# A change to a kernel

A Trainium2 kernel in raw Bass. Each change is traced through the code before it is run; then its result is given, and at the end why.

## The inputs

From the reference program:

~~~python
kernel_name = 'mk_xattn_seq_d1_seqx_r4_bf79f8'
_drawn_inputs = setup_inputs
def setup_inputs(seed: int=0):
    np.random.seed(seed)
    _w = jnp.asarray
    def _rec_inputs():
        import jax
        import jax.numpy as jnp
        _rk = jax.random.key(seed)
        x = -0.000125 + 0.9999 * jax.random.normal(jax.random.fold_in(_rk, 1), (32, 112, 512), jnp.float32)
        _lenS = 112 - jax.random.randint(jax.random.fold_in(_rk, 7), (32,), 0, max(1, 112 // 4) + 1, jnp.int32)
        _lenS2 = 375 - jax.random.randint(jax.random.fold_in(_rk, 8), (32,), 0, max(1, 375 // 4) + 1, jnp.int32)
        _ctx_1024P = jax.random.normal(jax.random.fold_in(_rk, 11), (32, 16, 256), jnp.float32)
        _ctx_1024c = jax.random.dirichlet(jax.random.fold_in(_rk, 511), 0.3 * jnp.ones((16,), jnp.float32), (32, 375))
        _ctx_1024t = jnp.einsum('bsk,bkd->bsd', _ctx_1024c, _ctx_1024P)
        _ctx_1024t = _ctx_1024t * jax.lax.rsqrt(jnp.mean(jnp.square(_ctx_1024t)) + 1e-12) * 0.953939
        ctx_1024 = 4.13588e-05 + 0.999923 * (_ctx_1024t + 0.3 * jax.random.normal(jax.random.fold_in(_rk, 611), (32, 375, 256), jnp.float32))
        return (x, ctx_1024)
    x, ctx_1024 = _rec_inputs()
    def _L0_xattn_setup():
        import jax, jax.numpy as jnp
        import numpy as np
        EPS = 1e-06
        def _rmsnorm(x, w):
            var = jnp.mean(jnp.square(x), axis=-1, keepdims=True)
            return x * jax.lax.rsqrt(var + EPS) * w
        key = jax.random.key(seed)
        ks = jax.random.split(key, 6)
        B, N, M = (4, 1024, 512)
        d_model, memory_dim = (512, 256)
        hidden_states = jax.random.normal(ks[0], (B, N, d_model), dtype=jnp.float32)
        memory = jax.random.normal(ks[1], (B, M, memory_dim), dtype=jnp.float32)
        W_mem = jax.random.normal(ks[2], (d_model, memory_dim), dtype=jnp.float32) / np.sqrt(memory_dim)
        W_gate = jax.random.normal(ks[3], (d_model, 2 * d_model), dtype=jnp.float32) / np.sqrt(2 * d_model)
        b_gate = jax.random.normal(ks[4], (d_model,), dtype=jnp.float32) * 0.01
        norm_w = jnp.ones((d_model,), dtype=jnp.float32)
        return {'hidden_states': hidden_states, 'memory': memory, 'W_mem': W_mem, 'W_gate': W_gate, 'b_gate': b_gate, 'norm_w': norm_w}
    _L0_xattn_all = _L0_xattn_setup()
    _L0_xattn_in = {k: v for k, v in _L0_xattn_all.items() if k in ('W_mem', 'W_gate', 'b_gate', 'norm_w')}
    del _L0_xattn_all
    return {'x': x, 'ctx_1024': ctx_1024, 'L0_xattn_W_mem': _L0_xattn_in['W_mem'], 'L0_xattn_W_gate': _L0_xattn_in['W_gate'], 'L0_xattn_b_gate': _L0_xattn_in['b_gate'], 'L0_xattn_norm_w': _L0_xattn_in['norm_w']}
def setup_inputs(seed=0):
    import zlib
    import numpy as np
    out = dict(_drawn_inputs(seed))
    spreads = {'L0_xattn_norm_w': (1.0, 0.2)}
    factors = {'L0_xattn_b_gate': 50.561}
    for name, (base, spread) in spreads.items():
        noise = np.random.default_rng([zlib.crc32(name.encode()), seed]).standard_normal(out[name].shape)
        drawn = base * np.exp(spread * noise) if base else spread * noise
        out[name] = jnp.asarray(drawn.astype(out[name].dtype))
    for name, factor in factors.items():
        out[name] = (out[name] * factor).astype(out[name].dtype)
    return out
~~~

## The kernel

This version passes the check below. Parts that the changes do not touch are left out, as marked.

~~~python
from contextlib import ExitStack
import concourse.bass as bass
from concourse import mybir
F32 = mybir.dt.float32
F32R = mybir.dt.float32r
ACT = mybir.ActivationFunctionType
ALU = mybir.AluOpType
AX = mybir.AxisListType
P = 128
BATCHES, ROWS, D = 32, 112, 512
KEYS, E = 375, 256
EPS = 1e-6
GROUP = 8
GROUPS = BATCHES // GROUP
COLS = GROUP * ROWS
TILES = COLS // P
DC, EC = D // P, E // P
KC = -(-KEYS // P)
KPAD = KC * P
KEVEN = KEYS + KEYS % 2
UNITS = [(0, 256), (256, 320), (576, 320)]
PIECES = len(UNITS) * EC
WARM_UP = (5, 3)
SPLIT_AT = (4, 6, 7)
X_SLOTS = 4
def unit_of(batch):
    end = (batch + 1) * ROWS
    return next(u for u, (c, n) in enumerate(UNITS) if end <= c + n)
def last_tile_of(unit):
    c, n = UNITS[unit]
    return (c + n - 1) // P
def x_slot_use(g, t):
    slot = t % X_SLOTS
    a_group = len(range(slot, TILES, X_SLOTS))
    return a_group * g + t // X_SLOTS + 1
def y_slot_use(g, t):
    a_group = len(range(t % 2, TILES, 2))
    return a_group * g + t // 2
def build_gated_cross_attention(nc, x_d, xT_d, mem_d, memT_d, wm_d, wgT_d, b_d, nw_d, out_d):
    ctx = ExitStack()
    with ctx:
        def sb(name, shape, dt=F32):
            return ctx.enter_context(nc.sbuf_tensor(name, shape, dt))
        def pb(name, shape):
            return ctx.enter_context(nc.psum_tensor(name, shape, F32))
        def sem(name):
            return ctx.enter_context(nc.semaphore(name))
# ... lines 48 to 50 left out
        wmT_hi, wmT_lo = (sb(f"wmT_{s}", [P, EC, D], F32R) for s in ("hi", "lo"))
        wgx_hi, wgx_lo = (sb(f"wgx_{s}", [P, DC, D], F32R) for s in ("hi", "lo"))
# ... lines 53 to 56 left out
        norm_w = sb("norm_w", [P, D])
        xT_raw = sb("xT_raw", [P, DC, COLS])
        xT_hi, xT_lo = (sb(f"xT_{s}", [P, DC, COLS], F32R) for s in ("hi", "lo"))
# ... lines 60 to 68 left out
        x_rows = sb("x_rows", [P, X_SLOTS, D])
        work = sb("work", [P, 8, D])
        z, h, y = work[:, 0:2], work[:, 2:4], work[:, 4:6]
        u, squares = work[:, 6], work[:, 7]
        top = sb("top", [ROWS, 2])
        shift = sb("shift", [ROWS, 2])
        total = sb("total", [ROWS, 2])
        share = sb("share", [ROWS, 2])
        meansq = sb("meansq", [P, 2])
        guarded = sb("guarded", [P, 2])
        rstd = sb("rstd", [P, 2])
        minus_half = sb("minus_half", [P, 1])
        eps = sb("eps", [P, 1])
        wgc_raw = work[:, 0:DC]
        wgx_raw = x_rows
        q_ps = [pb(f"q_ps{i}", [P, D]) for i in range(2)]
        score_ps = pb("score_ps", [P, D])
        pT_ps = pb("pT_ps", [P, D])
        am_bank = pb("am_bank", [P, D])
        ctx_ps = pb("ctx_ps", [P, D])
        gate_ps = [pb(f"gate_ps{i}", [P, D]) for i in range(2)]
        wga_ps = [ctx_ps, gate_ps[1]]
        wmT_ps = [pT_ps, am_bank]
        scores = score_ps[0:ROWS, 0:KEVEN]
        probsT = pT_ps[:, 0:KC * ROWS].rearrange("p (c n) -> p c n", c=KC)
        am_ps = am_bank[0:ROWS, 0:E]
        amT_ps = am_bank[:, E:E + EC * ROWS].rearrange("p (c n) -> p c n", c=EC)
        wmT_done, vectors_loaded = sem("wmT_done"), sem("vectors_loaded")
        wm_loaded = [sem(f"wm_loaded{i}") for i in range(2)]
        wgx_loaded = [sem(f"wgx_loaded{i}") for i in range(2)]
# ... lines 99 to 103 left out
        wgx_hi_ready, wgx_lo_ready = sem("wgx_hi_ready"), sem("wgx_lo_ready")
# ... lines 105 to 112 left out
        y_stored = [sem(f"y_stored{i}") for i in range(2)]
# ... lines 114 to 122 left out
        gate_x_done, gate_done, ctx_done = sem("gate_x_done"), sem("gate_done"), sem("ctx_done")
        z_ready, tanh_ready, u_ready, h_ready = sem("z_ready"), sem("tanh_ready"), sem("u_ready"), sem("h_ready")
        meansq_ready, guarded_ready, rstd_ready = sem("meansq_ready"), sem("guarded_ready"), sem("rstd_ready")
        y_ready = sem("y_ready")
        block = ctx.enter_context(nc.Block())
        @block.sync
        def _(sp):
            def load_xT(g, unit):
                c, n = UNITS[unit]
                sp.dma_start(xT_raw[:, :, c:c + n], xT_d[g, :, :, c:c + n]).then_inc(xT_loaded[unit], 16)
            def load_memory(batch, slot):
                sp.dma_start(memT_raw[:, slot], memT_d[batch]).then_inc(memT_loaded[slot], 16)
                sp.dma_start(mem_raw[:, slot], mem_d[batch]).then_inc(mem_loaded[slot], 16)
            def load_memory_after(n, slot):
                sp.wait_ge(memT_lo_ready, n + 1)
                sp.wait_ge(mem_lo_ready, n + 1)
                load_memory(n + 2, slot)
            def load_x(tile, slot):
                sp.dma_start(x_rows[:, slot], x_d[tile]).then_inc(x_loaded[slot], 16)
            def load_wgx(i):
                sp.dma_start(wgx_raw[:, half * i:half * (i + 1)],
                             wgT_d[:, half * i:half * (i + 1)]).then_inc(wgx_loaded[i], 16)
            c, n = UNITS[0]
            half = DC // 2
            sp.dma_start(wm_raw[:, 0:half], wm_d[:, 0:half]).then_inc(wm_loaded[0], 16)
            sp.dma_start(xT_raw[:, 0:half, c:c + n], xT_d[0, :, 0:half, c:c + n]).then_inc(x0_loaded, 16)
            sp.dma_start(wm_raw[:, half:DC], wm_d[:, half:DC]).then_inc(wm_loaded[1], 16)
            sp.dma_start(xT_raw[:, half:DC, c:c + n], xT_d[0, :, half:DC, c:c + n]).then_inc(xT_loaded[0], 16)
            for i in range(2):
                sp.dma_start(wgc_raw[:, half * i:half * (i + 1)],
                             wgT_d[:, DC + half * i:DC + half * (i + 1)]).then_inc(wgc_loaded[i], 16)
            sp.dma_start(memT_raw[:, 0], memT_d[0]).then_inc(memT_loaded[0], 16)
            load_xT(0, 1)
            load_wgx(0)
            sp.dma_start(mem_raw[:, 0], mem_d[0]).then_inc(mem_loaded[0], 16)
            load_xT(0, 2)
            load_wgx(1)
            load_memory(1, 1)
            load_memory_after(0, 0)
            sp.dma_start(b_gate[:], b_d.partition_broadcast(P)).then_inc(vectors_loaded, 16)
            sp.dma_start(norm_w[:], nw_d.partition_broadcast(P)).then_inc(vectors_loaded, 16)
            for slot in range(2):
                sp.sem_inc(y_stored[slot], 16)
            sp.wait_ge(wgx_lo_ready, DC)
            for t in range(X_SLOTS):
                load_x(t, t)
            def finish(g, t, last):
                sp.wait_ge(h_ready, TILES * g + t + 1)
                if t + X_SLOTS < TILES:
                    load_x(TILES * g + t + X_SLOTS, t % X_SLOTS)
                elif not last:
                    load_x(TILES * (g + 1) + t % X_SLOTS, t % X_SLOTS)
                sp.wait_ge(y_ready, TILES * g + t + 1)
                sp.dma_start(out_d[TILES * g + t], y[:, t % 2]).then_inc(y_stored[t % 2], 16)
            def group(g, last):
                for b in range(GROUP):
                    if not last or b + 3 < GROUP:
                        load_memory_after(GROUP * g + b + 1, (b + 1) % 2)
                    if not last and b in (1, 3, 5):
                        unit = b // 2
                        sp.wait_ge(xT_lo_ready, len(UNITS) * g + unit + 1)
                        load_xT(g + 1, unit)
                    if b >= 3:
                        finish(g, b - 3, last)
                finish(g, TILES - 2, last)
                finish(g, TILES - 1, last)
            with sp.Fori(0, GROUPS - 1) as g:
                group(g, False)
            group(GROUPS - 1, True)
            for slot in range(2):
                sp.wait_ge(y_stored[slot], 16 * (1 + y_slot_use(GROUPS, slot)))
        @block.tensor
        def _(pe):
            def product(out, lefts, rights, first=True, last=True):
                n = 3 * len(lefts)
                i = 0
                for (l_hi, l_lo), (r_hi, r_lo) in zip(lefts, rights):
                    for left, right in ((l_hi, r_hi), (l_hi, r_lo), (l_lo, r_hi)):
                        mm = pe.matmul(out, left, right, start=first and i == 0, stop=last and i == n - 1)
                        i += 1
                return mm
            WHOLE, OPEN, CLOSE = (True, True), (True, False), (False, True)
            def chunks_of(part, n):
                first, last = part
                return range(0 if first else n // 2, n if last else n // 2)
            def q_piece(g, unit, half, part=WHOLE):
                n = EC * unit + half
                if half == 0 and part[0]:
                    pe.wait_ge(xT_hi_ready, len(UNITS) * g + unit + 1)
                    pe.wait_ge(xT_lo_ready, len(UNITS) * g + unit + 1)
                if n >= 2 and part[0]:
                    pe.wait_ge(q_lo_ready, PIECES * g + n - 1)
                c, w = UNITS[unit]
                es = slice(half * P, (half + 1) * P)
                mm = product(q_ps[n % 2][:, 0:w],
                             [(wm_hi[:, i, es], wm_lo[:, i, es]) for i in chunks_of(part, DC)],
                             [(xT_hi[:, i, c:c + w], xT_lo[:, i, c:c + w]) for i in chunks_of(part, DC)], *part)
                if part[1]:
                    mm.then_inc(q_done, 1)
            def score(g, b):
                pe.wait_ge(q_lo_ready, PIECES * g + EC * (unit_of(b) + 1))
                pe.wait_ge(memT_hi_ready, GROUP * g + b + 1)
                pe.wait_ge(memT_lo_ready, GROUP * g + b + 1)
                cols = slice(b * ROWS, (b + 1) * ROWS)
                product(scores,
                        [(qT_hi[:, c, cols], qT_lo[:, c, cols]) for c in range(EC)],
                        [(memT_hi[:, b % 2, c], memT_lo[:, b % 2, c]) for c in range(EC)]).then_inc(scores_done, 1)
            def probs_turn(g, b):
                pe.wait_ge(probs_ready, GROUP * g + b + 1)
                for c in range(KC):
                    mm = pe.transpose(probsT[:, c], probs[:, b % 2, c * P:(c + 1) * P], ident[0:ROWS, 0:ROWS])
                mm.then_inc(pT_done, 1)
            def attend(g, b):
                pe.wait_ge(pT_lo_ready, GROUP * g + b + 1)
                pe.wait_ge(mem_hi_ready, GROUP * g + b + 1)
                pe.wait_ge(mem_lo_ready, GROUP * g + b + 1)
                if b > 0:
                    pe.wait_ge(amT_lo_ready, GROUP * g + b)
                product(am_ps,
                        [(pT_hi[:, b % 2, c], pT_lo[:, b % 2, c]) for c in range(KC)],
                        [(mem_hi[:, b % 2, c], mem_lo[:, b % 2, c]) for c in range(KC)]).then_inc(am_done, 1)
            def am_turn(g, b):
                pe.wait_ge(am_ready, GROUP * g + b + 1)
                for c in range(EC):
                    mm = pe.transpose(amT_ps[:, c], am[:, c * P:(c + 1) * P], ident[0:ROWS, 0:ROWS])
                mm.then_inc(amT_done, 1)
            def gate_x(g, t, part=WHOLE):
                pe.wait_ge(wgx_lo_ready, DC if part[1] else DC // 2)
                if t == 1:
                    pe.wait_ge(wga_lo_ready, EC)
                if t >= 2 and part[0]:
                    pe.wait_ge(z_ready, TILES * g + t - 1)
                cols = slice(t * P, (t + 1) * P)
                mm = product(gate_ps[t % 2][:],
                             [(xT_hi[:, i, cols], xT_lo[:, i, cols]) for i in chunks_of(part, DC)],
                             [(wgx_hi[:, i], wgx_lo[:, i]) for i in chunks_of(part, DC)], part[0], False)
                if part[1]:
                    mm.then_inc(gate_x_done, 1)
            def am_columns(t, part=WHOLE):
                cols = slice(t * P, (t + 1) * P)
                return [(amT_hi[:, c, cols], amT_lo[:, c, cols]) for c in chunks_of(part, EC)]
            def gate_am(g, t):
                pe.wait_ge(amT_lo_ready, GROUP * g + t + 2)
                product(gate_ps[t % 2][:], am_columns(t),
                        [(wga_hi[:, c], wga_lo[:, c]) for c in range(EC)], first=False).then_inc(gate_done, 1)
            def context(g, t, part=WHOLE):
                pe.wait_ge(wmT_lo_ready, EC)
                if t > 0 and part[0]:
                    pe.wait_ge(u_ready, TILES * g + t)
                mm = product(ctx_ps[:], am_columns(t, part),
                             [(wmT_hi[:, c], wmT_lo[:, c]) for c in chunks_of(part, EC)], *part)
                if part[1]:
                    mm.then_inc(ctx_done, 1)
            def fillers(g, b):
                if b == 0:
                    return ([(q_piece, 1, 1)], [(gate_x, 0, OPEN)], [(q_piece, 2, 0, OPEN)])
                if b == 1:
                    return ([(q_piece, 2, 0, CLOSE), (gate_x, 0, CLOSE)], [(gate_x, 1, OPEN)], [(q_piece, 2, 1, OPEN)])
                gates = [(q_piece, 2, 1, CLOSE), (gate_x, 1, CLOSE)] if b == 2 else [(gate_x, b - 1)]
                return (gates, [(gate_am, b - 2)], [(context, b - 2, OPEN if b == GROUP - 1 else WHOLE)])
            def group(g, last):
                for b in range(GROUP):
                    after_scores, after_probs, after_am = fillers(g, b)
                    if b > 0:
                        score(g, b)
                    for what, *which in after_scores:
                        what(g, *which)
                    probs_turn(g, b)
                    for what, *which in after_probs:
                        what(g, *which)
                    attend(g, b)
                    for what, *which in after_am:
                        what(g, *which)
                    am_turn(g, b)
                context(g, TILES - 2, CLOSE)
                if not last:
                    q_piece(g + 1, 0, 0)
                gate_am(g, TILES - 1)
                context(g, TILES - 1)
                if not last:
                    q_piece(g + 1, 0, 1)
                    q_piece(g + 1, 1, 0)
                    score(g + 1, 0)
            def warm_up(products):
                for _ in range(products):
                    pe.matmul(score_ps[:], zeros[:, 0:P], zeros[:], start=True, stop=True)
            def turn_wm(half):
                pe.wait_ge(wm_loaded[half], 16)
                for c in range(EC):
                    for i in range(half * DC // 2, (half + 1) * DC // 2):
                        mm = pe.transpose(wmT_ps[c][:, i * P:(i + 1) * P], wm_raw[:, i, c * P:(c + 1) * P], ident[:])
                mm.then_inc(wmT_done, 1)
            pe.wait_ge(zeros_ready, 1)
            warm_up(WARM_UP[0])
            pe.wait_ge(ident_ready, 1)
            turn_wm(0)
            warm_up(WARM_UP[1])
            pe.wait_ge(wm_lo_ready, 1)
            pe.wait_ge(x0_lo_ready, 1)
            c, n = UNITS[0]
            product(q_ps[0][:, 0:n], [(wm_hi[:, i, 0:P], wm_lo[:, i, 0:P]) for i in chunks_of(OPEN, DC)],
                    [(xT_hi[:, i, c:c + n], xT_lo[:, i, c:c + n]) for i in chunks_of(OPEN, DC)], *OPEN)
            turn_wm(1)
            pe.wait_ge(wm_lo_ready, 2)
            pe.wait_ge(xT_lo_ready, 1)
            q_piece(0, 0, 0, CLOSE)
            q_piece(0, 0, 1)
            for c in range(EC):
                for i in range(DC):
# ... lines 332 to 334 left out
                    mm = product(wga_ps[c][:], [(wm_hi[:, i, es], wm_lo[:, i, es])], [(wgc_hi[:, i], wgc_lo[:, i])],
                                 i == 0, i == DC - 1)
                mm.then_inc(wga_done, 1)
            score(0, 0)
            q_piece(0, 1, 0)
# ... lines 340 to 343 left out
        def _(act):
            def high(out, in_):
                return act.activation(out, in_, ACT.Copy)
            def split_xT(g, unit):
                c, n = UNITS[unit]
                act.wait_ge(xT_loaded[unit], 16 * (g + 1))
                high(xT_hi[:, :, c:c + n], xT_raw[:, :, c:c + n]).then_inc(xT_hi_ready, 1)
            def split_memT(g, b):
                act.wait_ge(memT_loaded[b % 2], 16 * (GROUP // 2 * g + b // 2 + 1))
                high(memT_hi[:, b % 2], memT_raw[:, b % 2]).then_inc(memT_hi_ready, 1)
            def split_mem(g, b):
                act.wait_ge(mem_loaded[b % 2], 16 * (GROUP // 2 * g + b // 2 + 1))
                high(mem_hi[:, b % 2], mem_raw[:, b % 2]).then_inc(mem_hi_ready, 1)
            def q_high(g, unit, half):
                c, w = UNITS[unit]
                n = EC * unit + half
                act.wait_ge(q_done, PIECES * g + n + 1)
                high(qT_hi[:, half, c:c + w], q_ps[n % 2][:, 0:w]).then_inc(q_hi_ready, 1)
            def exponentials(g, b):
                act.wait_ge(shift_ready, GROUP * g + b + 1)
                act.activation(probs[:, b % 2, 0:KEYS], scores[:, 0:KEYS], ACT.Exp,
                               bias=shift[:, b % 2:b % 2 + 1], scale=D ** -0.5,
                               accum_out=total[:, b % 2:b % 2 + 1]).then_inc(probs_ready, 1)
            def square(g, t):
                act.wait_ge(h_ready, TILES * g + t + 1)
                act.activation(squares, h[:, t % 2], ACT.Square, scale=D ** -0.5,
                               accum_out=meansq[:, t % 2:t % 2 + 1]).then_inc(meansq_ready, 1)
            def tanh(g, t):
                act.wait_ge(z_ready, TILES * g + t + 1)
                act.activation(z[:, t % 2], z[:, t % 2], ACT.Tanh, scale=0.5).then_inc(tanh_ready, 1)
            half = DC // 2
            c, n = UNITS[0]
            act.wait_ge(wm_loaded[0], 16)
            high(wm_hi[:, 0:half], wm_raw[:, 0:half]).then_inc(wm_hi_ready, 1)
            act.wait_ge(x0_loaded, 16)
            high(xT_hi[:, 0:half, c:c + n], xT_raw[:, 0:half, c:c + n]).then_inc(x0_hi_ready, 1)
            act.wait_ge(wm_loaded[1], 16)
            high(wm_hi[:, half:DC], wm_raw[:, half:DC]).then_inc(wm_hi_ready, 1)
            act.wait_ge(xT_loaded[0], 16)
            high(xT_hi[:, half:DC, c:c + n], xT_raw[:, half:DC, c:c + n]).then_inc(xT_hi_ready, 1)
            def wga_high(c):
                act.wait_ge(wga_done, c + 1)
                high(wga_hi[:, c], wga_ps[c][:]).then_inc(wga_hi_ready, 1)
            def wgx_high(i):
                act.wait_ge(wgx_loaded[i // half], 16)
                high(wgx_hi[:, i], wgx_raw[:, i]).then_inc(wgx_hi_ready, 1)
            for i in range(DC):
                act.wait_ge(wgc_loaded[i // half], 16)
                high(wgc_hi[:, i], wgc_raw[:, i]).then_inc(wgc_hi_ready, 1)
                if i == half - 1:
                    q_high(0, 0, 0)
            q_high(0, 0, 1)
            act.wait_ge(wmT_done, 2)
            for c in range(EC):
                high(wmT_hi[:, c], wmT_ps[c][:]).then_inc(wmT_hi_ready, 1)
            split_memT(0, 0)
            split_xT(0, 1)
# ... lines 401 to 408 left out
            for i in range(half, DC):
                wgx_high(i)
            act.wait_ge(padding_ready, 1)
            def group(g, last):
                for b in range(GROUP):
                    ahead = not last or b + 1 < GROUP
                    after = (g, b + 1) if b + 1 < GROUP else (g + 1, 0)
                    if b > 0 and ahead:
                        split_memT(*after)
                    if b > 0:
                        exponentials(g, b)
                    if b > 0 and ahead:
                        split_mem(*after)
                    if b >= 3:
                        square(g, b - 3)
                    if b in (1, 2):
                        q_high(g, 2, b - 1)
                    act.wait_ge(pT_done, GROUP * g + b + 1)
                    high(pT_hi[:, b % 2], probsT).then_inc(pT_hi_ready, 1)
                    if b == 0:
                        split_memT(*after)
                        q_high(g, 1, 1)
                        split_mem(*after)
                    if not last and b in SPLIT_AT:
                        unit = SPLIT_AT.index(b)
                        act.wait_ge(gate_x_done, TILES * g + last_tile_of(unit) + 1)
                        split_xT(g + 1, unit)
                    act.wait_ge(share_ready, GROUP * g + b + 1)
                    act.wait_ge(am_done, GROUP * g + b + 1)
                    act.activation(am[:], am_ps, ACT.Copy,
                                   scale=share[:, b % 2:b % 2 + 1]).then_inc(am_ready, 1)
                    if b >= 2:
                        tanh(g, b - 2)
                    act.wait_ge(amT_done, GROUP * g + b + 1)
                    high(amT_hi[:, :, b * ROWS:(b + 1) * ROWS], amT_ps).then_inc(amT_hi_ready, 1)
                square(g, TILES - 2)
                if not last:
                    q_high(g + 1, 0, 0)
                tanh(g, TILES - 1)
                if not last:
                    q_high(g + 1, 0, 1)
                square(g, TILES - 1)
                if not last:
                    q_high(g + 1, 1, 0)
                    exponentials(g + 1, 0)
            with act.Fori(0, GROUPS - 1) as g:
                group(g, False)
            group(GROUPS - 1, True)
        @block.vector
        def _(dve):
            def low(out, in_, high):
                return dve.tensor_tensor(out, in_, high.bitcast(F32), ALU.subtract)
            def q_low(g, unit, half):
                c, w = UNITS[unit]
                n = EC * unit + half
                dve.wait_ge(q_hi_ready, PIECES * g + n + 1)
                low(qT_lo[:, half, c:c + w], q_ps[n % 2][:, 0:w],
                    qT_hi[:, half, c:c + w]).then_inc(q_lo_ready, 1)
            def maximum(g, b):
                s = slice(b % 2, b % 2 + 1)
                dve.wait_ge(scores_done, GROUP * g + b + 1)
                dve.tensor_reduce(top[:, s], scores[:, 0:KEYS], AX.X, ALU.max).then_inc(top_ready, 1)
                dve.wait_ge(top_ready, GROUP * g + b + 1)
                dve.tensor_scalar(shift[:, s], top[:, s], -D ** -0.5, None, ALU.mult).then_inc(shift_ready, 1)
            def shares(g, b):
                s = slice(b % 2, b % 2 + 1)
                dve.wait_ge(probs_ready, GROUP * g + b + 1)
                dve.reciprocal(share[:, s], total[:, s]).then_inc(share_ready, 1)
            def pT_low(g, b):
                dve.wait_ge(pT_hi_ready, GROUP * g + b + 1)
                low(pT_lo[:, b % 2], probsT, pT_hi[:, b % 2]).then_inc(pT_lo_ready, 1)
            def amT_low(g, b):
                cols = slice(b * ROWS, (b + 1) * ROWS)
                dve.wait_ge(amT_hi_ready, GROUP * g + b + 1)
                low(amT_lo[:, :, cols], amT_ps, amT_hi[:, :, cols]).then_inc(amT_lo_ready, 1)
            def add_bias(g, t):
                dve.wait_ge(vectors_loaded, 32)
                dve.wait_ge(gate_done, TILES * g + t + 1)
                dve.tensor_tensor(z[:, t % 2], gate_ps[t % 2][:], b_gate[:], ALU.add).then_inc(z_ready, 1)
            def gate_context(g, t):
                dve.wait_ge(tanh_ready, TILES * g + t + 1)
                dve.wait_ge(ctx_done, TILES * g + t + 1)
                dve.scalar_tensor_tensor(out=u, in0=z[:, t % 2], scalar=1.0, in1=ctx_ps[:],
                                         op0=ALU.add, op1=ALU.mult).then_inc(u_ready, 1)
            def fuse(g, t):
                dve.wait_ge(x_loaded[t % X_SLOTS], 16 * x_slot_use(g, t))
                dve.wait_ge(u_ready, TILES * g + t + 1)
                dve.scalar_tensor_tensor(out=h[:, t % 2], in0=u, scalar=0.5, in1=x_rows[:, t % X_SLOTS],
                                         op0=ALU.mult, op1=ALU.add).then_inc(h_ready, 1)
            def norm(g, t):
                dve.wait_ge(rstd_ready, TILES * g + t + 1)
                dve.wait_ge(y_stored[t % 2], 16 * (y_slot_use(g, t) + 1))
                dve.scalar_tensor_tensor(out=y[:, t % 2], in0=h[:, t % 2], scalar=rstd[:, t % 2:t % 2 + 1],
                                         in1=norm_w[:], op0=ALU.mult, op1=ALU.mult).then_inc(y_ready, 1)
            dve.memset(zeros[:], 0.0).then_inc(zeros_ready, 1)
            dve.memset(probs[:, :, KEYS:KPAD], 0.0).then_inc(padding_ready, 1)
            dve.memset(minus_half[:], -0.5).then_inc(constants_ready, 1)
            dve.memset(eps[:], EPS).then_inc(constants_ready, 1)
            half = DC // 2
            c, n = UNITS[0]
# ... lines 509 to 511 left out
            low(xT_lo[:, 0:half, c:c + n], xT_raw[:, 0:half, c:c + n],
                xT_hi[:, 0:half, c:c + n]).then_inc(x0_lo_ready, 1)
            dve.wait_ge(wm_hi_ready, 2)
            low(wm_lo[:, half:DC], wm_raw[:, half:DC], wm_hi[:, half:DC]).then_inc(wm_lo_ready, 1)
            dve.wait_ge(xT_hi_ready, 1)
            low(xT_lo[:, half:DC, c:c + n], xT_raw[:, half:DC, c:c + n],
                xT_hi[:, half:DC, c:c + n]).then_inc(xT_lo_ready, 1)
            def wmT_low(c):
                dve.wait_ge(wmT_hi_ready, c + 1)
                low(wmT_lo[:, c], wmT_ps[c][:], wmT_hi[:, c]).then_inc(wmT_lo_ready, 1)
            def wga_low(c):
                dve.wait_ge(wga_hi_ready, c + 1)
                low(wga_lo[:, c], wga_ps[c][:], wga_hi[:, c]).then_inc(wga_lo_ready, 1)
            def wgx_low(i):
                dve.wait_ge(wgx_hi_ready, i + 1)
                low(wgx_lo[:, i], wgx_raw[:, i], wgx_hi[:, i]).then_inc(wgx_lo_ready, 1)
            for i in range(DC):
                dve.wait_ge(wgc_hi_ready, i + 1)
# ... lines 530 to 536 left out
            dve.wait_ge(xT_hi_ready, 2)
            low(xT_lo[:, :, c:c + n], xT_raw[:, :, c:c + n], xT_hi[:, :, c:c + n]).then_inc(xT_lo_ready, 1)
            wga_low(0)
            for i in range(half):
# ... lines 541 to 546 left out
            def group(g, last):
                for b in range(GROUP):
                    if b >= 3:
                        gate_context(g, b - 3)
                    if b >= 1:
                        amT_low(g, b - 1)
                    if b > 0:
                        maximum(g, b)
                    if b >= 3:
                        fuse(g, b - 3)
                    shares(g, b)
                    pT_low(g, b)
                    if b == 0:
                        q_low(g, 1, 1)
                    if b in (1, 2):
                        q_low(g, 2, b - 1)
                    if b >= 2:
                        add_bias(g, b - 2)
                    if b >= 3:
                        norm(g, b - 3)
                amT_low(g, GROUP - 1)
                gate_context(g, TILES - 2)
                fuse(g, TILES - 2)
                if not last:
                    q_low(g + 1, 0, 0)
                add_bias(g, TILES - 1)
                norm(g, TILES - 2)
                gate_context(g, TILES - 1)
                fuse(g, TILES - 1)
                if not last:
                    q_low(g + 1, 0, 1)
                    maximum(g + 1, 0)
                    q_low(g + 1, 1, 0)
                norm(g, TILES - 1)
            with dve.Fori(0, GROUPS - 1) as g:
                group(g, False)
            group(GROUPS - 1, True)
        @block.gpsimd
        def _(pool):
            def low(out, in_, high):
                return pool.tensor_tensor(out, in_, high.bitcast(F32), ALU.subtract)
            def split_xT(g, unit):
                c, n = UNITS[unit]
                pool.wait_ge(xT_hi_ready, len(UNITS) * g + unit + 1)
                low(xT_lo[:, :, c:c + n], xT_raw[:, :, c:c + n], xT_hi[:, :, c:c + n]).then_inc(xT_lo_ready, 1)
            def split_memT(g, b):
                pool.wait_ge(memT_hi_ready, GROUP * g + b + 1)
                low(memT_lo[:, b % 2], memT_raw[:, b % 2], memT_hi[:, b % 2]).then_inc(memT_lo_ready, 1)
            def split_mem(g, b):
                pool.wait_ge(mem_hi_ready, GROUP * g + b + 1)
                low(mem_lo[:, b % 2], mem_raw[:, b % 2], mem_hi[:, b % 2]).then_inc(mem_lo_ready, 1)
            def inverse_rms(g, t):
                s = slice(t % 2, t % 2 + 1)
                pool.wait_ge(meansq_ready, TILES * g + t + 1)
                pool.tensor_tensor(guarded[:, s], meansq[:, s], eps[:], ALU.add).then_inc(guarded_ready, 1)
                pool.wait_ge(guarded_ready, TILES * g + t + 1)
                pool.tensor_tensor(rstd[:, s], guarded[:, s], minus_half[:], ALU.pow).then_inc(rstd_ready, 1)
            pool.memset(ident[:], 0.0).then_inc(blank_ready, 1)
            pool.wait_ge(blank_ready, 1)
            pool.affine_select(out=ident[:], in_=ident[:], compare_op=ALU.not_equal, fill=1.0, base=0,
                               pattern=[[-1, P]], channel_multiplier=1).then_inc(ident_ready, 1)
            pool.wait_ge(constants_ready, 2)
            split_memT(0, 0)
            split_mem(0, 0)
            pool.wait_ge(xT_lo_ready, 2)
            split_xT(0, 2)
            def group(g, last):
                for b in range(GROUP):
                    ahead = not last or b + 1 < GROUP
                    after = (g, b + 1) if b + 1 < GROUP else (g + 1, 0)
                    if ahead:
                        split_memT(*after)
                    if b >= 3:
                        inverse_rms(g, b - 3)
                    if ahead:
                        split_mem(*after)
                    if not last and b in SPLIT_AT:
                        split_xT(g + 1, SPLIT_AT.index(b))
                inverse_rms(g, TILES - 2)
                inverse_rms(g, TILES - 1)
            with pool.Fori(0, GROUPS - 1) as g:
                group(g, False)
            group(GROUPS - 1, True)
def kernel(x, ctx_1024, L0_xattn_W_mem, L0_xattn_W_gate, L0_xattn_b_gate, L0_xattn_norm_w):
    import numpy as np
    import concourse.bacc as bacc
    from concourse.bass_utils import run_bass_kernel_spmd
    x, memory, w_mem, w_gate, b_gate, norm_w = (
        np.asarray(a) for a in (x, ctx_1024, L0_xattn_W_mem, L0_xattn_W_gate, L0_xattn_b_gate, L0_xattn_norm_w))
    def chunked(a):
        *lead, rows, n = a.shape
        return np.ascontiguousarray(np.swapaxes(a.reshape(*lead, rows // P, P, n), -3, -2))
    def padded(a, axis, size):
        width = [(0, 0)] * a.ndim
        width[axis] = (0, size - a.shape[axis])
        return np.pad(a, width)
    arrays = {
        "x": np.ascontiguousarray(x.reshape(GROUPS * TILES, P, D)),
        "xT": chunked(np.swapaxes(x.reshape(GROUPS, COLS, D), 1, 2)),
        "mem": chunked(padded(memory, 1, KPAD)),
        "memT": chunked(padded(np.swapaxes(memory, 1, 2), 2, KEVEN)),
        "wm": chunked(w_mem),
        "wgT": chunked(w_gate.T),
        "b": np.ascontiguousarray(b_gate),
        "nw": np.ascontiguousarray(norm_w),
    }
    nc = bacc.Bacc("TRN2", target_bir_lowering=False, num_devices=1)
    args = [nc.dram_tensor(f"in_{n}", a.shape, F32, kind="ExternalInput").ap() for n, a in arrays.items()]
    out = nc.dram_tensor("out", (GROUPS * TILES, P, D), F32, kind="ExternalOutput").ap()
    build_gated_cross_attention(nc, *args, out)
    r = run_bass_kernel_spmd(nc, [{f"in_{n}": a for n, a in arrays.items()}], core_ids=[0])
    return r.results[0]["out"].reshape(BATCHES, ROWS, D)
~~~

## The check

Each version is built for the chip and then run in the instruction-level simulator with its race detector on. The run must end, and the outputs must be finite and agree with the reference within bounds. A version can fail by a data race, a semaphore race, a deadlock, NaN or inf, wrong values, a read of memory that it has not written, or a refusal by the build. The simulator fills memory that was never written with NaN and refuses most reads of bytes that still belong to an earlier tile. The race detector takes semaphore waits and drains, with what follows from them, as order. Queue order serves between TensorE's matmuls and transposes, except in the row-tile case below; on another engine it does not order a compute instruction's write after an earlier compute instruction's read, whatever the distance. It also counts as data races, when nothing orders them, two engines on one PSUM bank and 32-partition quadrant, reads included; two matmuls from different row tiles of one tiling mode into one bank and quadrant; and two Pool instructions in which different Q7 cores both read or both write the same 16 partitions, the cores being counted from each operand's start partition. A wait on an engine's compute instruction covers its earlier compute instructions. Most reads of SBUF or PSUM bytes last written under another tensor's name are refused, padding included.

## Change 1, to the kernel above

~~~diff
--- before.py
+++ after.py
@@ -20,8 +20,10 @@
 KEVEN = KEYS + KEYS % 2
 UNITS = [(0, 256), (256, 320), (576, 320)]
 PIECES = len(UNITS) * EC
-WARM_UP = (5, 3)
+WARM_UP = (6, 2)
 SPLIT_AT = (4, 6, 7)
+ALL = slice(0, D)
+HALVES = [slice(0, D // 2), slice(D // 2, D)]
 X_SLOTS = 4
 def unit_of(batch):
     end = (batch + 1) * ROWS
@@ -29,6 +31,7 @@
 def last_tile_of(unit):
     c, n = UNITS[unit]
     return (c + n - 1) // P
+LAST_SLOT = (TILES - 1) % 2
 def x_slot_use(g, t):
     slot = t % X_SLOTS
     a_group = len(range(slot, TILES, X_SLOTS))
@@ -74,8 +77,8 @@
         shift = sb("shift", [ROWS, 2])
         total = sb("total", [ROWS, 2])
         share = sb("share", [ROWS, 2])
-        meansq = sb("meansq", [P, 2])
-        guarded = sb("guarded", [P, 2])
+        meansq = sb("meansq", [P, 4])
+        guarded = sb("guarded", [P, 4])
         rstd = sb("rstd", [P, 2])
         minus_half = sb("minus_half", [P, 1])
         eps = sb("eps", [P, 1])
@@ -89,6 +92,7 @@
         gate_ps = [pb(f"gate_ps{i}", [P, D]) for i in range(2)]
         wga_ps = [ctx_ps, gate_ps[1]]
         wmT_ps = [pT_ps, am_bank]
+        late_ps = [ctx_ps, gate_ps[LAST_SLOT - 1]]
         scores = score_ps[0:ROWS, 0:KEVEN]
         probsT = pT_ps[:, 0:KC * ROWS].rearrange("p (c n) -> p c n", c=KC)
         am_ps = am_bank[0:ROWS, 0:E]
@@ -185,12 +189,16 @@
                     if b >= 3:
                         finish(g, b - 3, last)
                 finish(g, TILES - 2, last)
-                finish(g, TILES - 1, last)
+                if not last:
+                    finish(g, TILES - 1, last)
             with sp.Fori(0, GROUPS - 1) as g:
                 group(g, False)
             group(GROUPS - 1, True)
+            for i, cols in enumerate(HALVES):
+                sp.wait_ge(y_ready, TILES * GROUPS + i)
+                sp.dma_start(out_d[TILES * GROUPS - 1][:, cols], y[:, LAST_SLOT, cols]).then_inc(y_stored[LAST_SLOT], 16)
             for slot in range(2):
-                sp.wait_ge(y_stored[slot], 16 * (1 + y_slot_use(GROUPS, slot)))
+                sp.wait_ge(y_stored[slot], 16 * (1 + y_slot_use(GROUPS, slot) + (slot == LAST_SLOT)))
         @block.tensor
         def _(pe):
             def product(out, lefts, rights, first=True, last=True):
@@ -201,23 +209,22 @@
                         mm = pe.matmul(out, left, right, start=first and i == 0, stop=last and i == n - 1)
                         i += 1
                 return mm
-            WHOLE, OPEN, CLOSE = (True, True), (True, False), (False, True)
+            WHOLE, OPEN, CLOSE = (0, 4), (0, 2), (2, 4)
             def chunks_of(part, n):
-                first, last = part
-                return range(0 if first else n // 2, n if last else n // 2)
+                return range(part[0] * n // 4, part[1] * n // 4)
             def q_piece(g, unit, half, part=WHOLE):
                 n = EC * unit + half
-                if half == 0 and part[0]:
+                if half == 0 and part[0] == 0:
                     pe.wait_ge(xT_hi_ready, len(UNITS) * g + unit + 1)
                     pe.wait_ge(xT_lo_ready, len(UNITS) * g + unit + 1)
-                if n >= 2 and part[0]:
+                if n >= 2 and part[0] == 0:
                     pe.wait_ge(q_lo_ready, PIECES * g + n - 1)
                 c, w = UNITS[unit]
                 es = slice(half * P, (half + 1) * P)
                 mm = product(q_ps[n % 2][:, 0:w],
                              [(wm_hi[:, i, es], wm_lo[:, i, es]) for i in chunks_of(part, DC)],
-                             [(xT_hi[:, i, c:c + w], xT_lo[:, i, c:c + w]) for i in chunks_of(part, DC)], *part)
-                if part[1]:
+                             [(xT_hi[:, i, c:c + w], xT_lo[:, i, c:c + w]) for i in chunks_of(part, DC)], part[0] == 0, part[1] == 4)
+                if part[1] == 4:
                     mm.then_inc(q_done, 1)
             def score(g, b):
                 pe.wait_ge(q_lo_ready, PIECES * g + EC * (unit_of(b) + 1))
@@ -247,16 +254,16 @@
                     mm = pe.transpose(amT_ps[:, c], am[:, c * P:(c + 1) * P], ident[0:ROWS, 0:ROWS])
                 mm.then_inc(amT_done, 1)
             def gate_x(g, t, part=WHOLE):
-                pe.wait_ge(wgx_lo_ready, DC if part[1] else DC // 2)
+                pe.wait_ge(wgx_lo_ready, part[1] * DC // 4)
                 if t == 1:
                     pe.wait_ge(wga_lo_ready, EC)
-                if t >= 2 and part[0]:
+                if t >= 2 and part[0] == 0:
                     pe.wait_ge(z_ready, TILES * g + t - 1)
                 cols = slice(t * P, (t + 1) * P)
                 mm = product(gate_ps[t % 2][:],
                              [(xT_hi[:, i, cols], xT_lo[:, i, cols]) for i in chunks_of(part, DC)],
-                             [(wgx_hi[:, i], wgx_lo[:, i]) for i in chunks_of(part, DC)], part[0], False)
-                if part[1]:
+                             [(wgx_hi[:, i], wgx_lo[:, i]) for i in chunks_of(part, DC)], part[0] == 0, False)
+                if part[1] == 4:
                     mm.then_inc(gate_x_done, 1)
             def am_columns(t, part=WHOLE):
                 cols = slice(t * P, (t + 1) * P)
@@ -265,24 +272,27 @@
                 pe.wait_ge(amT_lo_ready, GROUP * g + t + 2)
                 product(gate_ps[t % 2][:], am_columns(t),
                         [(wga_hi[:, c], wga_lo[:, c]) for c in range(EC)], first=False).then_inc(gate_done, 1)
-            def context(g, t, part=WHOLE):
+            def context(g, t, part=WHOLE, cols=ALL, bank=ctx_ps):
                 pe.wait_ge(wmT_lo_ready, EC)
-                if t > 0 and part[0]:
+                if t > 0 and part[0] == 0:
                     pe.wait_ge(u_ready, TILES * g + t)
-                mm = product(ctx_ps[:], am_columns(t, part),
-                             [(wmT_hi[:, c], wmT_lo[:, c]) for c in chunks_of(part, EC)], *part)
-                if part[1]:
+                mm = product(bank[:, cols], am_columns(t, part),
+                             [(wmT_hi[:, c, cols], wmT_lo[:, c, cols]) for c in chunks_of(part, EC)],
+                             part[0] == 0, part[1] == 4)
+                if part[1] == 4:
                     mm.then_inc(ctx_done, 1)
-            def fillers(g, b):
+            def fillers(g, b, last):
                 if b == 0:
                     return ([(q_piece, 1, 1)], [(gate_x, 0, OPEN)], [(q_piece, 2, 0, OPEN)])
                 if b == 1:
                     return ([(q_piece, 2, 0, CLOSE), (gate_x, 0, CLOSE)], [(gate_x, 1, OPEN)], [(q_piece, 2, 1, OPEN)])
+                if b == GROUP - 1 and last:
+                    return ([(gate_x, b - 1, (0, 3))], [(gate_am, b - 2)], [(context, b - 2, OPEN)])
                 gates = [(q_piece, 2, 1, CLOSE), (gate_x, 1, CLOSE)] if b == 2 else [(gate_x, b - 1)]
-                return (gates, [(gate_am, b - 2)], [(context, b - 2, OPEN if b == GROUP - 1 else WHOLE)])
+                return (gates, [(gate_am, b - 2)], [(context, b - 2)])
             def group(g, last):
                 for b in range(GROUP):
-                    after_scores, after_probs, after_am = fillers(g, b)
+                    after_scores, after_probs, after_am = fillers(g, b, last)
                     if b > 0:
                         score(g, b)
                     for what, *which in after_scores:
@@ -294,12 +304,16 @@
                     for what, *which in after_am:
                         what(g, *which)
                     am_turn(g, b)
-                context(g, TILES - 2, CLOSE)
-                if not last:
+                if last:
+                    context(g, TILES - 2, CLOSE)
+                    gate_x(g, TILES - 1, (3, 4))
+                    gate_am(g, TILES - 1)
+                    for cols, bank in zip(HALVES, late_ps):
+                        context(g, TILES - 1, cols=cols, bank=bank)
+                else:
                     q_piece(g + 1, 0, 0)
-                gate_am(g, TILES - 1)
-                context(g, TILES - 1)
-                if not last:
+                    gate_am(g, TILES - 1)
+                    context(g, TILES - 1)
                     q_piece(g + 1, 0, 1)
                     q_piece(g + 1, 1, 0)
                     score(g + 1, 0)
@@ -321,7 +335,7 @@
             pe.wait_ge(x0_lo_ready, 1)
             c, n = UNITS[0]
             product(q_ps[0][:, 0:n], [(wm_hi[:, i, 0:P], wm_lo[:, i, 0:P]) for i in chunks_of(OPEN, DC)],
-                    [(xT_hi[:, i, c:c + n], xT_lo[:, i, c:c + n]) for i in chunks_of(OPEN, DC)], *OPEN)
+                    [(xT_hi[:, i, c:c + n], xT_lo[:, i, c:c + n]) for i in chunks_of(OPEN, DC)], True, False)
             turn_wm(1)
             pe.wait_ge(wm_lo_ready, 2)
             pe.wait_ge(xT_lo_ready, 1)
@@ -364,10 +378,11 @@
                 act.activation(probs[:, b % 2, 0:KEYS], scores[:, 0:KEYS], ACT.Exp,
                                bias=shift[:, b % 2:b % 2 + 1], scale=D ** -0.5,
                                accum_out=total[:, b % 2:b % 2 + 1]).then_inc(probs_ready, 1)
-            def square(g, t):
-                act.wait_ge(h_ready, TILES * g + t + 1)
-                act.activation(squares, h[:, t % 2], ACT.Square, scale=D ** -0.5,
-                               accum_out=meansq[:, t % 2:t % 2 + 1]).then_inc(meansq_ready, 1)
+            def square(g, t, cols=ALL, i=0):
+                slot = t % 2 if cols == ALL else 2 + i
+                act.wait_ge(h_ready, TILES * g + t + 1 + i)
+                act.activation(squares[:, cols], h[:, t % 2, cols], ACT.Square, scale=D ** -0.5,
+                               accum_out=meansq[:, slot:slot + 1]).then_inc(meansq_ready, 1)
             def tanh(g, t):
                 act.wait_ge(z_ready, TILES * g + t + 1)
                 act.activation(z[:, t % 2], z[:, t % 2], ACT.Tanh, scale=0.5).then_inc(tanh_ready, 1)
@@ -447,8 +462,11 @@
                 tanh(g, TILES - 1)
                 if not last:
                     q_high(g + 1, 0, 1)
-                square(g, TILES - 1)
-                if not last:
+                if last:
+                    for i, cols in enumerate(HALVES):
+                        square(g, TILES - 1, cols, i)
+                else:
+                    square(g, TILES - 1)
                     q_high(g + 1, 1, 0)
                     exponentials(g + 1, 0)
             with act.Fori(0, GROUPS - 1) as g:
@@ -485,21 +503,22 @@
                 dve.wait_ge(vectors_loaded, 32)
                 dve.wait_ge(gate_done, TILES * g + t + 1)
                 dve.tensor_tensor(z[:, t % 2], gate_ps[t % 2][:], b_gate[:], ALU.add).then_inc(z_ready, 1)
-            def gate_context(g, t):
+            def gate_context(g, t, cols=ALL, i=0, bank=ctx_ps):
                 dve.wait_ge(tanh_ready, TILES * g + t + 1)
-                dve.wait_ge(ctx_done, TILES * g + t + 1)
-                dve.scalar_tensor_tensor(out=u, in0=z[:, t % 2], scalar=1.0, in1=ctx_ps[:],
+                dve.wait_ge(ctx_done, TILES * g + t + 1 + i)
+                dve.scalar_tensor_tensor(out=u[:, cols], in0=z[:, t % 2, cols], scalar=1.0, in1=bank[:, cols],
                                          op0=ALU.add, op1=ALU.mult).then_inc(u_ready, 1)
-            def fuse(g, t):
+            def fuse(g, t, cols=ALL, i=0):
                 dve.wait_ge(x_loaded[t % X_SLOTS], 16 * x_slot_use(g, t))
-                dve.wait_ge(u_ready, TILES * g + t + 1)
-                dve.scalar_tensor_tensor(out=h[:, t % 2], in0=u, scalar=0.5, in1=x_rows[:, t % X_SLOTS],
+                dve.wait_ge(u_ready, TILES * g + t + 1 + i)
+                dve.scalar_tensor_tensor(out=h[:, t % 2, cols], in0=u[:, cols], scalar=0.5,
+                                         in1=x_rows[:, t % X_SLOTS, cols],
                                          op0=ALU.mult, op1=ALU.add).then_inc(h_ready, 1)
-            def norm(g, t):
+            def norm(g, t, cols=ALL):
                 dve.wait_ge(rstd_ready, TILES * g + t + 1)
                 dve.wait_ge(y_stored[t % 2], 16 * (y_slot_use(g, t) + 1))
-                dve.scalar_tensor_tensor(out=y[:, t % 2], in0=h[:, t % 2], scalar=rstd[:, t % 2:t % 2 + 1],
-                                         in1=norm_w[:], op0=ALU.mult, op1=ALU.mult).then_inc(y_ready, 1)
+                dve.scalar_tensor_tensor(out=y[:, t % 2, cols], in0=h[:, t % 2, cols],
+                                         scalar=rstd[:, t % 2:t % 2 + 1], in1=norm_w[:, cols], op0=ALU.mult, op1=ALU.mult).then_inc(y_ready, 1)
             dve.memset(zeros[:], 0.0).then_inc(zeros_ready, 1)
             dve.memset(probs[:, :, KEYS:KPAD], 0.0).then_inc(padding_ready, 1)
             dve.memset(minus_half[:], -0.5).then_inc(constants_ready, 1)
@@ -570,14 +589,21 @@
                 if not last:
                     q_low(g + 1, 0, 0)
                 add_bias(g, TILES - 1)
-                norm(g, TILES - 2)
-                gate_context(g, TILES - 1)
-                fuse(g, TILES - 1)
-                if not last:
+                if last:
+                    for i, cols in enumerate(HALVES):
+                        gate_context(g, TILES - 1, cols, i, late_ps[i])
+                        fuse(g, TILES - 1, cols, i)
+                    norm(g, TILES - 2)
+                    for cols in HALVES:
+                        norm(g, TILES - 1, cols)
+                else:
+                    norm(g, TILES - 2)
+                    gate_context(g, TILES - 1)
+                    fuse(g, TILES - 1)
                     q_low(g + 1, 0, 1)
                     maximum(g + 1, 0)
                     q_low(g + 1, 1, 0)
-                norm(g, TILES - 1)
+                    norm(g, TILES - 1)
             with dve.Fori(0, GROUPS - 1) as g:
                 group(g, False)
             group(GROUPS - 1, True)
@@ -623,10 +649,20 @@
                     if not last and b in SPLIT_AT:
                         split_xT(g + 1, SPLIT_AT.index(b))
                 inverse_rms(g, TILES - 2)
-                inverse_rms(g, TILES - 1)
+                if not last:
+                    inverse_rms(g, TILES - 1)
             with pool.Fori(0, GROUPS - 1) as g:
                 group(g, False)
             group(GROUPS - 1, True)
+            a, b = slice(2, 3), slice(3, 4)
+            n = TILES * GROUPS
+            pool.wait_ge(meansq_ready, n)
+            pool.tensor_tensor(guarded[:, a], meansq[:, a], eps[:], ALU.add).then_inc(guarded_ready, 1)
+            pool.wait_ge(guarded_ready, n)
+            pool.wait_ge(meansq_ready, n + 1)
+            pool.tensor_tensor(guarded[:, b], guarded[:, a], meansq[:, b], ALU.add).then_inc(guarded_ready, 1)
+            pool.wait_ge(guarded_ready, n + 1)
+            pool.tensor_tensor(rstd[:, LAST_SLOT:LAST_SLOT + 1], guarded[:, b], minus_half[:], ALU.pow).then_inc(rstd_ready, 1)
 def kernel(x, ctx_1024, L0_xattn_W_mem, L0_xattn_W_gate, L0_xattn_b_gate, L0_xattn_norm_w):
     import numpy as np
     import concourse.bacc as bacc
~~~

### Trace

1. Hunks in order.
 - Constants: `WARM_UP` becomes (6, 2); `ALL`, `HALVES` and `LAST_SLOT` are added. TILES = 896/128 = 7, so LAST_SLOT = 0.
 - `meansq` and `guarded` widen to 4 columns.
 - `late_ps = [ctx_ps, gate_ps[LAST_SLOT - 1]]`, index -1, is gate_ps[1].
 - SP: the final tile's store leaves `finish` and becomes two half stores; the final wait rises for slot 0.
 - PE: parts become quarter ranges. `context` gains columns and a bank. Tile 5's context is whole in looped groups; in the last group gate_x(6) is split 3+1 and context(6) runs as two halves.
 - ACT: `square(6)` runs in halves in the last group.
 - DVE: gate_context, fuse and norm run in halves, with norm(5) moved after both fuses.
 - Pool: a new tail replaces the last inverse_rms.

2. Warm-up. Both calls write score_ps from `zeros` after `zeros_ready`, and score(0,0) comes later on TensorE. Only the counts move.

3. Part ranges. `range(part[0] * n // 4, part[1] * n // 4)`: for n=4, WHOLE is 0..3, OPEN 0..1, CLOSE 2..3, (0,3) is 0..2, (3,4) is 3. For n=2, OPEN is 0 and CLOSE is 1. Start flags need `part[0] == 0`. The direct product at start-up now passes `True, False`, which is what OPEN meant. gate_x waits on wgx_lo_ready for 2, 3 or 4, matching the chunks it reads.

4. Looped groups, b=7. context(g,5) is now whole before am_turn. Does it have its columns? Tile 5 covers 640..767, in batches 5 and 6; gate_am(g,5) just before waits `amT_lo_ready` at 8g+7. Its u_ready wait of 7g+5 was already taken at the same place by the former OPEN part. amT_low for batch 7 writes columns from 784, disjoint. ctx_done still rises once per tile.

5. Last group, g=3, on PE. At b=7, gate_x(6,(0,3)) opens gate_ps[0] after z_ready 26, which is add_bias(4), the previous reader. gate_am(5) uses gate_ps[1] and context(5,OPEN) uses ctx_ps, so no other group opens in gate_ps[0]. After am_turn come context(5,CLOSE), giving ctx_done 27; gate_x(6,(3,4)) with no start; then gate_am(6) after amT_lo_ready 32, giving gate_done 28. The missing gate_x_done from the first part delays nobody: split_xT waits on it only when not last, and the second part raises it.

6. Does context(6) half 1 collide in gate_ps[1]? It writes columns 256..511 with start. The last reader there is add_bias(5). PE waits u_ready >= 21+6 = 27, raised by gate_context(5), which follows add_bias(5) on DVE; by the check's rule that covers the earlier instruction. gate_context(5) also waits tanh_ready, which depends on z_ready from add_bias(5). While PE writes it, DVE may read ctx_ps or gate_ps[0], other banks. The Trainium skill's PSUM page says collisions are by bank and quadrant, so neighbouring banks are harmless. Half 0 writes ctx_ps after gate_context(5) read it, through the same wait. start clears the whole bank's bits there, but no other open group lives in either bank.

7. DVE halves. gate_context(6,i) waits ctx_done 28 and 29, raised by the two contexts in turn. Does u get overwritten while fuse(5) still reads it? norm(5) no longer stands between. gate_context(6,0) waits tanh_ready 28; tanh(6) waits z_ready 28; add_bias(6) follows fuse(5) on DVE. That chain covers fuse(5). The second half writes other bytes than fuse(6,0) reads. fuse waits u_ready 28 and 29.

8. h[:,0]: readers of tile 4 were norm(4) and square(4). norm(4) is on DVE before gate_context(6,0), whose u_ready 28 fuse(6,0) awaits; norm(4) itself waited for rstd, hence square(4). norm(5) reads h[:,1], untouched by tile 6.

9. `squares`: formerly fuse(6) followed norm(5), which implied square(5) had ended. With norm(5) moved, is square(6,0) ordered after square(5)'s write of the same bytes? ACT runs square(5), tanh(6), square(6,0). tanh_ready 28 covers square(5); gate_context(6,0) waits for it; u_ready 28, fuse(6,0), h_ready 28 lead back to square(6,0). The order survives by this other route. square(6,1) writes the other half.

10. Statistics. `slot = t % 2 if cols == ALL else 2 + i` gives columns 2 and 3, raising meansq_ready to 28 and 29. Pool: inverse_rms through tile 5 leaves guarded_ready and rstd_ready at 27. The tail waits meansq 28, writes guarded column 2 and reaches 28, waits it, waits meansq 29, writes column 3 and reaches 29, waits it, then pow writes rstd[:,0] and rstd_ready is 28. Each Pool read after a Pool write has a wait. eps is added once; each half carries scale D^-0.5, so the sum is the full mean square. rstd[:,0] last read by norm(4): square(6,0) waits h_ready 28, after norm(4). Closed. All operands are SBUF [P,1] from partition 0, legal for Pool.

11. norm(6) halves wait rstd_ready 28, which follows h_ready 29, so both fuses are visible. y slot: `y_slot_use(3,6)` = 4*3+3 = 15, wait 256; initial 16 plus 15 stores of 16 is 256. The second half's wait has the same value, already met. y_ready becomes 28 and 29.

12. SP: after finish(3,5) the tail waits y_ready 28, then 29, storing each half. The removed finish(3,6) did only an h_ready wait, a y_ready wait and the store; no x load was due. Two stores share y_stored[0]; the Trainium skill's DMA page warns that intermediate counts mislead, but the only later wait is the full sum: 16*(1+16+1) = 288 = 16+240+32. Slot 1: 16*13 = 208 = 16+12*16.

13. Deadlock in the tail? amT_low(7) → gate_am(6) → add_bias(6) → tanh(6) → gate_context(6) halves → fuses → squares → Pool tail → norm(6). norm(5) needs rstd 27, from square(5), which needs only fuse(5). context(6) needs u_ready 27 from gate_context(5), which needs ctx_done 27 from CLOSE, which has no further wait. No cycle.

14. Weighing. Space grows by 16 bytes a partition. The left-out lines are unchanged and no changed name is seen to depend on them. The riskiest access is the half context in gate_ps[1], closed by `pe.wait_ge(u_ready, TILES * g + t)`; next is `squares`, closed through tanh_ready. No fault was found, so a pass is expected.

Verdict before the run: it passes the check (chance of passing: 92 in 100).

### Result

The version passed the check.

## Why change 1 passed

A near version failed with a data race:

~~~text
PsumBankConflict: PSUM bank conflict (core 0): DVE READ(ctx_ps) and the earlier PE WRITE(ctx_ps) both use PSUM bank 5, partitions 0-31, and nothing orders them: the earlier instruction is PE instruction #1646 and engine DVE is only synchronized with PE instructions through #1640.
Prior Instruction I-1551 :  PE Matmult out=[dt.float32@ctx_ps_set+256:[[512, 128], [1, 256]]] in=[dt.float32r@wmT_hi_set+768:[[1024, 128], [1, 256]], dt.float32r@amT_lo_set+1664:[[1792, 128], [1, 128]]] start_tensor_calc=False stop_tensor_calc=True tile_size=(128, 128) tile_position=(0, 0)  update:S[ctx_done]++1
[cut]
~~~

From that version to this one (the hunks that bear on the fault; 4 others are left out):

~~~diff
--- before.py
+++ after.py
@@ -93,4 +93,5 @@
         wga_ps = [ctx_ps, gate_ps[1]]
         wmT_ps = [pT_ps, am_bank]
+        late_ps = [ctx_ps, gate_ps[LAST_SLOT - 1]]
         scores = score_ps[0:ROWS, 0:KEVEN]
         probsT = pT_ps[:, 0:KC * ROWS].rearrange("p (c n) -> p c n", c=KC)
@@ -272,9 +273,9 @@
                 product(gate_ps[t % 2][:], am_columns(t),
                         [(wga_hi[:, c], wga_lo[:, c]) for c in range(EC)], first=False).then_inc(gate_done, 1)
-            def context(g, t, part=WHOLE, cols=ALL):
+            def context(g, t, part=WHOLE, cols=ALL, bank=ctx_ps):
                 pe.wait_ge(wmT_lo_ready, EC)
                 if t > 0 and part[0] == 0:
                     pe.wait_ge(u_ready, TILES * g + t)
-                mm = product(ctx_ps[:, cols], am_columns(t, part),
+                mm = product(bank[:, cols], am_columns(t, part),
                              [(wmT_hi[:, c, cols], wmT_lo[:, c, cols]) for c in chunks_of(part, EC)],
                              part[0] == 0, part[1] == 4)
@@ -308,6 +309,6 @@
                     gate_x(g, TILES - 1, (3, 4))
                     gate_am(g, TILES - 1)
-                    for cols in HALVES:
-                        context(g, TILES - 1, cols=cols)
+                    for cols, bank in zip(HALVES, late_ps):
+                        context(g, TILES - 1, cols=cols, bank=bank)
                 else:
                     q_piece(g + 1, 0, 0)
@@ -503,8 +504,8 @@
                 dve.wait_ge(gate_done, TILES * g + t + 1)
                 dve.tensor_tensor(z[:, t % 2], gate_ps[t % 2][:], b_gate[:], ALU.add).then_inc(z_ready, 1)
-            def gate_context(g, t, cols=ALL, i=0):
+            def gate_context(g, t, cols=ALL, i=0, bank=ctx_ps):
                 dve.wait_ge(tanh_ready, TILES * g + t + 1)
                 dve.wait_ge(ctx_done, TILES * g + t + 1 + i)
-                dve.scalar_tensor_tensor(out=u[:, cols], in0=z[:, t % 2, cols], scalar=1.0, in1=ctx_ps[:, cols],
+                dve.scalar_tensor_tensor(out=u[:, cols], in0=z[:, t % 2, cols], scalar=1.0, in1=bank[:, cols],
                                          op0=ALU.add, op1=ALU.mult).then_inc(u_ready, 1)
             def fuse(g, t, cols=ALL, i=0):
@@ -591,5 +592,5 @@
                 if last:
                     for i, cols in enumerate(HALVES):
-                        gate_context(g, TILES - 1, cols, i)
+                        gate_context(g, TILES - 1, cols, i, late_ps[i])
                         fuse(g, TILES - 1, cols, i)
                     norm(g, TILES - 2)
~~~

The final context is the place most likely to break: PE issues both halves one after the other, and DVE may start on the first once `ctx_done` reaches 28. In the near version both halves went to `ctx_ps`. The message names that pair: a DVE read of ctx_ps and the PE write at `ctx_ps_set+256`, the second half, in bank 5, partitions 0-31, with nothing ordering them. The two touch different columns; the rule, in the message and on the PSUM page alike, goes by bank and quadrant, so disjoint columns do not help.

Here `late_ps = [ctx_ps, gate_ps[LAST_SLOT - 1]]` sends the second half to gate_ps[1], and `bank[:, cols]` is used by writer and reader alike. DVE reads ctx_ps after `ctx_done` 28 and gate_ps[1] after 29. The earlier reader of gate_ps[1], add_bias(5), is covered by `pe.wait_ge(u_ready, TILES * g + t)` at 27, since gate_context(5) follows it on DVE.

Four other hunks between the two versions are not printed here; the message names only ctx_ps.

On a chip. No chip run of this version is shown, and a pass in the simulator leaves that open.

The trace in hindsight. Steps 6 and 7 decided it: the halves lie in different banks, gate_ps[1] was released by `u_ready` 27, and the reads wait for `ctx_done` 28 and 29. The recounts hold: TILES 7, LAST_SLOT 0, y_stored 256, 288 and 208, guarded_ready 28 and 29. The pass settles the doubts on `squares`, the y_stored totals and the Pool tail for the simulator only. Step 14's word on left-out lines rests on unseen text.

To carry over. When one PSUM result is split into column halves so that another engine can read the first while TensorE writes the second, check that the halves lie in different banks and that the borrowed bank's last reader is covered by a wait.
